# A change to a kernel

A Trainium2 kernel in raw Bass. Each change is traced through the code before it is run; then its result is given, and at the end why.

## The inputs

The reference program's inputs, by name, type and shape:

~~~text
L0_attn_hidden_states: float32 [8, 512, 256]
L0_attn_in_proj_w: float32 [1024, 256]
L0_attn_conv_w: float32 [512, 4]
L0_attn_conv_b: float32 [512]
L0_attn_x_proj_w: float32 [48, 512]
L0_attn_dt_proj_w: float32 [512, 16]
L0_attn_dt_proj_b: float32 [512]
L0_attn_A_log: float32 [512, 16]
L0_attn_D: float32 [512]
L0_attn_out_proj_w: float32 [256, 512]
L0_ffn_gate_w: float32 [16, 256]
L0_ffn_sgate_w: float32 [1, 256]
L0_ffn_w13: float32 [16, 352, 256]
L0_ffn_w2: float32 [16, 256, 176]
L0_ffn_shared_gate_up_w: float32 [1408, 256]
L0_ffn_shared_down_w: float32 [256, 704]
L1_attn_proj_in_w: float32 [256, 256]
L1_attn_proj_in_b: float32 [256]
L1_attn_proj_out_w: float32 [256, 256]
L1_attn_proj_out_b: float32 [256]
L1_attn_A: float32 [256, 16]
L1_attn_B_w: float32 [16, 256]
L1_attn_C_w: float32 [256, 16]
L1_attn_D_param: float32 [256]
L1_ffn_gate_kernel: float32 [256, 8]
L1_ffn_w0_kernel: float32 [8, 256, 512]
L1_ffn_w1_kernel: float32 [8, 256, 512]
L1_ffn_wo_kernel: float32 [8, 512, 256]
~~~

## The kernel

This version passes the check below. Parts that the changes do not touch are left out, as marked.

~~~python
from collections import namedtuple
from contextlib import ExitStack
import numpy as np
# ... lines 4 to 9 stand in the diff
AX = mybir.AxisListType
P = 128
BATCH, L, D = 8, 512, 256
KD = D // P
DI, CONV, NST, RANK = 512, 4, 16, 16
CB = DI // P
XD = RANK + 2 * NST
E0, K0, I0, IS = 16, 4, 176, 704
E1, K1, I1 = 8, 2, 512
# ... lines 19 to 25 stand in the diff
UM = GROUPS * CB
US = GROUPS * KD
PS = US // KD
BC_RING, DA_RING, H_RING, W_RING = 4, 2, 4, 4
EPART = 32
PARAMS = [("w_in", KD * 2 * DI), ("w_x", CB * XD), ("w_out", CB * D), ("w_dt", DI), ("c_w", D),
          ("w_pin", KD * D), ("w_pout", KD * D), ("w_b", KD * NST), ("gate0", KD * (E0 + 1)),
# ... lines 33 to 47 left out
Y_LAG = 3
DVE_C = 4
Done = namedtuple("Done", "front back ssm f0 f1")
# ... lines 51 to 56 left out
BACK = [("unit", u) for u in range(UM + Y_LAG)] + [("out", m) for m in range(KD + 1)] + [
# ... lines 58 to 61 left out
def spread(tiles, *parts):
    plan = [[] for _ in range(tiles)]
    for d, pieces, lo, hi in parts:
        for i, (name, n) in enumerate(pieces):
            plan[lo + i * (hi - lo) // len(pieces)].append((d, name, n))
    return plan
class Steps:
# ... lines 69 to 71 left out
        self.start, self.base, self.n = self.n, self.n + (i - 1) * self.per_row, 0
    def behind(self):
        assert self.n == self.per_row, self.n
        self.base, self.n = self.start + (BATCH - 3) * self.per_row, 0
# ... lines 76 to 82 stand in the diff
        def ps(name, shape):
            return ctx.enter_context(nc.psum_tensor(name, shape, F32))
        def sem(name):
            return ctx.enter_context(nc.semaphore(name))
# ... lines 87 to 98 left out
        before = cols("before", a=E0)
        sel_sb = sb("sel_sb", [3 * EPART, T0 + E1, P], BF16)
        mean_w = sb("mean_w", [P, P])
        eps_b = sb("eps_b", [P, 1])
# ... lines 103 to 112 left out
        y = sb("y", [P, CB, L])
        z_act = sb("z_act", [P, CB, L])
        x_dbl = sb("x_dbl", [XD, L])
        b_bc = sb("b_bc", [P, BC_RING, NS, L])
# ... lines 117 to 130 stand in the diff
        pre_f = sb("pre_f", [P, KD, L])
        sq_f = sb("sq_f", [P, KD, L])
        rstd_f = sb("rstd_f", [P, L])
        coef_parts = sb("coef_parts", [3 * EPART, L], BF16)
# ... lines 135 to 137 left out
        logits = sb("logits", [P, TT, E0 + 1])
        prob = sb("prob", [P, TT, E0 + 1])
        coef = sb("coef", [P, TT, E0 + 1])
        rank = sb("rank", [P, TT, E0])
# ... lines 142 to 159 stand in the diff
        bc_stored, dl_stored = sem("bc_stored"), sem("dl_stored")
        b_loaded = [sem(f"b_loaded{i}") for i in range(BC_RING)]
        c_loaded = [sem(f"c_loaded{i}") for i in range(BC_RING)]
        softplus_log = sem("softplus_log")
        delta_done, u_done = sem("delta_done"), sem("u_done")
        da_done, bx_done, scanned = sem("da_done"), sem("bx_done"), sem("scanned")
        hc_done, y_added = sem("hc_done"), sem("y_added")
        paired, reduced = sem("paired"), sem("reduced")
        y_gated = sem("y_gated")
        squared, rstd_done = sem("squared"), sem("rstd_done")
        x_ready = [sem(f"x{i}_ready") for i in (1, 2, 3)]
        s_log, s_delta, ssm_pre = sem("s_log"), sem("s_delta"), sem("ssm_pre")
        w_loaded = [sem(f"w_loaded{i}") for i in range(W_RING)]
        side_filled, side_drained = sem("side_filled"), sem("side_drained")
        shifted, prob_done, coef_done = sem("shifted"), sem("prob_done"), sem("coef_done")
        gu_filled, tanh_g_done, gu_drained = sem("gu_filled"), sem("tanh_g_done"), sem("gu_drained")
        tile_done = sem("tile_done")
        out_drained = sem("out_drained")
        norm_filled, norm_drained = sem("norm_filled"), sem("norm_drained")
        squared_f, rstd_f_done = sem("squared_f"), sem("rstd_f_done")
        out_ready, out_stored = sem("out_ready"), sem("out_stored")
        def ffn_count(d, per_tile, extra=0):
            return d.f0 * (T0 * per_tile + extra) + d.f1 * (T1 * per_tile + extra)
# ... lines 183 to 186 left out
        def filled(d, j, ssm=False):
# ... lines 188 to 192 left out
        def count(n):
            if isinstance(n, int):
                return max(n, 0)
            assert n.min_val > 0, n
            return n
        def counts(eng, *values):
            return [n if isinstance(n, int) else eng.to_reg(n) for n in map(count, values)]
        def schedule(eng, piece, head=None, tile=None, norm=None, steps=None):
            def slot(layer, d, former, parts):
# ... lines 202 to 204 left out
                for t in range(TILES[layer]):
                    if tile:
                        tile(layer, d, t)
                    for dd, name, n in plan[t]:
                        piece(dd, name, n)
            def alone(layer, d):
                if norm:
# ... lines 212 to 219 stand in the diff
            alone(0, first)
            piece(Done(2, 1, 0, 1, 0), *BACK[-1])
            slot(0, second, None, [(second, SSM, 0, SSM_END), (second._replace(ssm=1), FRONT, SSM_END, T0)])
            def ffn1_and_scan(i):
                d = Done(i + 2, i + 1, i, i + 1, i - 1)
                slot(1, d, (0, d._replace(f0=i)), [(d, BACK[:UM + Y_LAG], 0, T1 - TAIL),
                                                   (d, BACK[UM + Y_LAG:], T1 - TAIL, T1)])
            def ffn0_and_ssm(i, front):
                d = Done(i + 2, i + 2, i, i + 1, i)
                slot(0, d, (1, d._replace(f1=i - 1)), [(d, SSM, 0, SSM_END),
                                                       (d._replace(ssm=i + 1), front, SSM_END, T0)])
# ... lines 231 to 250 left out
        def _(sp):
            sp.dma_start(par[:], params).then_inc(par_loaded, 16)
            sp.dma_start(sel_sb[:], sel).then_inc(par_loaded, 16)
            def load_x(d):
# ... lines 255 to 257 left out
                sp.wait_ge(x_ready[0], count(d.back))
                sp.dma_start(x_in[:], xT[:, :, bass.ds(at, L)]).then_inc(x_loaded, 16)
# ... lines 260 to 262 left out
            def load_bc(d, g):
                slot, former = g % BC_RING, g - BC_RING
                used = 0 if former < 0 else (former // 2) * 2 * CB + 2 * CB - 1 + former % 2
                bc_stored_n, bx_done_n = counts(sp, 16 * (d.back + 1), units(d, used))
                sp.wait_ge(bc_stored, bc_stored_n)
                sp.wait_ge(bx_done, bx_done_n)
                sp.dma_start(b_bc[:, slot], rows_of(bc_dram[0:NST, :], g)).then_inc(b_loaded[slot], 16)
                x_ready_n, y_added_n = counts(sp, d.ssm, d.back * UM + used)
                sp.wait_ge(x_ready[2], x_ready_n)
                sp.wait_ge(y_added, y_added_n)
                sp.dma_start(c_bc[:, slot], rows_of(bc_dram[NST:2 * NST, :], g)).then_inc(c_loaded[slot], 16)
            def load_delta(d, g):
                slot, former = g % BC_RING, g - BC_RING
                dl_stored_n, bx_done_n = counts(sp, 16 * (d.ssm + 1), units(d, max(KD * (former + 1), 0)))
                sp.wait_ge(dl_stored, dl_stored_n)
                sp.wait_ge(bx_done, bx_done_n)
# ... lines 279 to 285 stand in the diff
                    at = sp.snap(at)
                sp.wait_ge(out_ready, count(d.f1 + 1))
                sp.dma_start(out[:, :, bass.ds(at, L)], pre_f[:]).then_inc(out_stored, 16)
# ... lines 289 to 294 stand in the diff
                elif name == "unit" and n in (2 * CB + Y_LAG - 1, 4 * CB + Y_LAG - 1):
                    g = BC_RING + 2 * (n // (2 * CB) - 1)
                    load_bc(d, g)
                    load_bc(d, g + 1)
                elif name == "s_unit" and n == 0:
                    for g in range(BC_RING):
                        load_delta(d, g)
# ... lines 302 to 307 stand in the diff
                    store(former[1])
            def tile(layer, d, t):
                if t + W_RING - 1 < TILES[layer]:
                    load_weights(layer, d, t + W_RING - 1)
            def norm(layer, d):
                if layer:
                    store(d)
            schedule(sp, piece, head, tile, norm)
            sp.wait_ge(out_stored, 16 * (BATCH + 1))
# ... lines 317 to 327 stand in the diff
                if u == 0:
# ... lines 329 to 337 stand in the diff
                    pool.wait_ge(reduced, count(d.ssm * PS + u // KD - 1))
                else:
                    pool.wait_ge(y_added, count(d.back * UM + u - H_RING + 1))
                nc.gpsimd.tensor_tensor(h_buf[:, u % H_RING], src.to_broadcast([P, NS, L]),
                                        b_bc[:, g % BC_RING], ALU.mult).then_inc(bx_done, 1)
            def times_c(d, u):
                g, _ = mixer_unit(u)
                pool.wait_ge(scanned, count(units(d, u + 1)))
                pool.wait_ge(c_loaded[g % BC_RING], count(16 * (d.back * (GROUPS // BC_RING) + g // BC_RING + 1)))
                h = h_buf[:, u % H_RING]
                nc.gpsimd.tensor_tensor(h, h, c_bc[:, g % BC_RING], ALU.mult).then_inc(hc_done, 1)
            def piece(d, name, n):
                if name == "unit":
                    if n < UM:
                        scan_input(d, n, False)
                    if 1 <= n <= UM and not on_dve(n - 1):
                        times_c(d, n - 1)
                elif name == "s_unit" and n < US:
                    scan_input(d, n, True)
            schedule(pool, piece)
        @block.scalar
        def _(act):
# ... lines 360 to 364 left out
            nc.scalar.activation(neg_a[:], a_log, ACT.Exp).then_inc(prep_act, 1)
            nc.scalar.activation(decay[:], a_s, ACT.Exp, scale=-1.0).then_inc(prep_act, 1)
            act.wait_ge(prep_pool, 1)
            act.wait_ge(prep_dve, 3)
            def conv_input(d, m):
                act.wait_ge(mix_filled, count(filled(d, F_X + m)))
                act.wait_ge(conv_done, count(d.front * CB + m - 1))
                nc.scalar.copy(x_pad[:, m % 2, CONV - 1:], mix_ps[:]).then_inc(mix_drained, 1)
# ... lines 373 to 376 left out
            def rows_out(d):
                act.wait_ge(mix_filled, count(filled(d, F_XP)))
                act.wait_ge(bc_stored, count(16 * d.front))
                nc.scalar.copy(x_dbl[:], mix_ps[0:XD, :]).then_inc(mix_drained, 1)
                act.wait_ge(mix_drained, count(drained(d, F_XP + 1)))
                act.wait_ge(y_added, count(d.back * UM))
                act.dma_start(bc_dram, x_dbl[RANK:XD, :]).then_inc(bc_stored, 16)
            def delta_in(d, m):
                act.wait_ge(mix_filled, count(filled(d, F_DT + m)))
                act.wait_ge(da_done, count(d.back * UM))
                nc.scalar.activation(delta[:, m], mix_ps[:], ACT.Identity,
                                     bias=dt_b[:, m:m + 1]).then_inc(mix_drained, 1)
            def softplus(d):
                act.wait_ge(mix_drained, count(drained(d, F_DT + CB)))
                link(nc.scalar.activation(y[:], delta[:], ACT.Abs))
                link(nc.scalar.activation(y[:], y[:], ACT.Exp, scale=-1.0))
                nc.scalar.activation(y[:], y[:], ACT.Ln, bias=1.0).then_inc(softplus_log, 1)
            def z_in(d, m):
                act.wait_ge(mix_filled, count(filled(d, F_Z + m)))
                act.wait_ge(silu_done, count(d.front * 2 * CB + CB + m - 1))
                nc.scalar.activation(tanh_m[:, m % 2], mix_ps[:], ACT.Tanh, scale=0.5).then_inc(tanh_done, 1)
                nc.scalar.activation(z_act[:, m], mix_ps[:], ACT.Copy, scale=0.5).then_inc(mix_drained, 1)
            def decays(d, u):
                g, c = mixer_unit(u)
                act.wait_ge(delta_done, count(d.back + 1))
                act.wait_ge(scanned, count(units(d, u - DA_RING + 1)))
                for j in range(NS):
                    last = nc.scalar.activation(d_a[:, u % DA_RING, j, 1:L], delta[:, c, 1:L], ACT.Exp,
                                                scale=neg_a[:, c, g * NS + j:g * NS + j + 1])
# ... lines 406 to 417 stand in the diff
                act.wait_ge(mix_drained, count(drained(d, S_DL + 1)))
# ... lines 419 to 426 stand in the diff
                        conv_tanh(d, n - 1)
                elif name == "x_proj":
                    rows_out(d)
                elif name == "dt":
                    delta_in(d, n)
                elif name == "softplus":
                    softplus(d)
                elif name == "z" and n < CB:
                    z_in(d, n)
                elif name == "unit" and n < UM:
                    decays(d, n)
                elif name == "b_mean":
                    square(drained(d, B_MEAN + 1))
                elif name == "b_var":
                    inv_std(filled(d, B_VAR), drained(d, B_VAR + 1))
                elif name == "xp":
                    act.wait_ge(mix_filled, count(filled(d, S_XP + n, True)))
                    act.wait_ge(y_added, count(d.back * UM))
                    nc.scalar.activation(xp[:, n], mix_ps[:], ACT.Identity,
                                         bias=b_pin[:, n:n + 1]).then_inc(mix_drained, 1)
                elif name == "s_delta":
                    ssm_delta(d)
                elif name == "s_plus":
                    act.wait_ge(s_delta, count(d.ssm + 1))
                    act.wait_ge(bx_done, count(units(d)))
                    act.dma_start(dl_dram, sp_d).then_inc(dl_stored, 16)
                elif name == "c_y" and n == 0:
                    act.wait_ge(reduced, count((d.ssm + 1) * PS))
                    nc.scalar.copy(h_sum, mix_ps[0:NST, :]).then_inc(mix_drained, 1)
                elif name == "s_out":
                    act.wait_ge(mix_filled, count(filled(d, S_PO + n, True)))
                    nc.scalar.activation(pre[:, n], mix_ps[:], ACT.Identity,
                                         bias=b_pout[:, n:n + 1]).then_inc(mix_drained, 1)
                elif name == "s_mean":
                    square(drained(d, S_MEAN + 1))
                elif name == "s_var":
                    inv_std(filled(d, S_VAR, True), drained(d, S_VAR + 1))
            def gate_tanh(layer, d, t):
                act.wait_ge(gu_filled, count(ffn_count(d, 1) + t + 1))
                act.wait_ge(gu_drained, count(ffn_count(d, 1) + t - 1))
                nc.scalar.activation(tanh_g[:, t % 2], gate_ps[t % 2][:], ACT.Tanh,
                                     scale=0.5).then_inc(tanh_g_done, 1)
            def norm_square(n):
                act.wait_ge(norm_drained, count(2 * n - 1))
                nc.scalar.activation(sq_f[:], pre_f[:], ACT.Square).then_inc(squared_f, 1)
            def norm_inv_std(n):
                act.wait_ge(norm_filled, count(2 * n))
                nc.scalar.activation(rstd_f[:], out_ps[1][:], ACT.Ln, bias=eps_b[:]).then_inc(norm_drained, 1)
                act.wait_ge(norm_drained, count(2 * n))
# ... lines 476 to 481 stand in the diff
                nc.scalar.activation(prob[:, :, 0:e], coef[:, :, 0:e], ACT.Exp).then_inc(prob_done, 1)
                if former:
                    norm_square(d.f0 + d.f1)
                gate_tanh(layer, d, 0)
                if former:
                    norm_inv_std(d.f0 + d.f1)
# ... lines 488 to 490 left out
            def norm(layer, d):
                norm_square(d.f0 + d.f1 + 1)
                norm_inv_std(d.f0 + d.f1 + 1)
            schedule(act, piece, head, tile, norm, steps)
        @block.vector
        def _(dve):
# ... lines 497 to 511 left out
            def on_blocks(a):
                return a.rearrange("p (a l) -> p a l", a=1).to_broadcast([P, KD, L])
            def flat(a):
                return a.rearrange("p a l -> p (a l)")
            def convolve(d, m):
                mix_drained_n, silu_done_n = counts(dve, drained(d, F_X + m + 1), d.front * 2 * CB + m - 1)
                dve.wait_ge(mix_drained, mix_drained_n)
# ... lines 519 to 527 left out
            def conv_silu(d, m):
# ... lines 529 to 533 left out
                nc.vector.scalar_tensor_tensor(xu[:, m], tanh_m[:, m % 2], 1.0, half_x[:, m % 2],
                                               ALU.add, ALU.mult).then_inc(silu_done, 1)
            def delta_and_u(d):
# ... lines 537 to 542 left out
                for m in range(CB):
                    last = nc.vector.tensor_scalar(y[:, m], xu[:, m], d_m[:, m:m + 1], None, ALU.mult)
                link(last)
                nc.vector.tensor_tensor(xu[:], xu[:], delta[:], ALU.mult).then_inc(u_done, 1)
            def z_silu(d, m):
                tanh_done_n, mix_drained_n = counts(dve, d.front * 2 * CB + CB + m + 1, drained(d, F_Z + m + 1))
                dve.wait_ge(tanh_done, tanh_done_n)
                dve.wait_ge(mix_drained, mix_drained_n)
                nc.vector.scalar_tensor_tensor(z_act[:, m], tanh_m[:, m % 2], 1.0, z_act[:, m],
                                               ALU.add, ALU.mult).then_inc(silu_done, 1)
            def scan(d, u):
# ... lines 554 to 557 left out
                nc.vector.tensor_tensor_scan(h, flat(d_a[:, u % DA_RING]), h, 0.0,
                                             ALU.mult, ALU.add).then_inc(scanned, 1)
            def add_y(d, u):
                g, c = mixer_unit(u)
                h = h_buf[:, u % H_RING]
                if on_dve(u):
# ... lines 564 to 567 left out
                    nc.vector.tensor_tensor(h, h, c_bc[:, g % BC_RING], ALU.mult).then_inc(dve_step, 1)
                    product, former = counts(dve, steps.next(), d.back * UM + u)
                    dve.wait_ge(dve_step, product)
                else:
                    product, former = counts(dve, pool_c(d, u), d.back * UM + u)
                    dve.wait_ge(hc_done, product)
                dve.wait_ge(y_added, former)
                for j in range(NS):
                    last = nc.vector.tensor_tensor(y[:, c], y[:, c], h[:, j], ALU.add)
                    if j < NS - 1:
                        link(last)
                last.then_inc(y_added, 1)
            def gate_y(d):
                y_added_n, silu_done_n = counts(dve, (d.back + 1) * UM, (d.back + 1) * 2 * CB)
                dve.wait_ge(y_added, y_added_n)
                dve.wait_ge(silu_done, silu_done_n)
                nc.vector.tensor_tensor(y[:], y[:], z_act[:], ALU.mult).then_inc(y_gated, 1)
            def residual(d, m):
                dve.wait_ge(mix_filled, count(filled(d, B_OUT + m)))
                nc.vector.tensor_tensor(pre[:, m], mix_ps[:], x_in[:, m], ALU.add).then_inc(mix_drained, 1)
            def center(mean_filled, signal, n):
# ... lines 589 to 600 stand in the diff
                for j in range(NS):
                    s = g * NS + j
                    last = nc.vector.tensor_tensor_scan(h[:, j], decay[:, c, s:s + 1].to_broadcast([P, L]),
                                                        h[:, j], 0.0, ALU.mult, ALU.add)
                last.then_inc(scanned, 1)
                if c == KD - 1:
# ... lines 607 to 613 stand in the diff
                        conv_silu(d, n - 1)
                elif name == "u_y":
                    delta_and_u(d)
                elif name == "z" and n >= 1:
                    z_silu(d, n - 1)
                elif name == "unit":
                    if n >= Y_LAG:
                        add_y(d, n - Y_LAG)
                    if n < UM:
                        scan(d, n)
                elif name == "out":
                    if n == 0:
                        gate_y(d)
                    else:
                        residual(d, n - 1)
                elif name == "b_mean":
                    center(filled(d, B_MEAN), mix_drained, drained(d, B_OUT + KD))
                elif name == "b_norm":
                    scale(d, xs[0], x_ready[0])
                elif name == "s_plus":
                    dve.wait_ge(s_log, count(d.ssm + 1))
                    nc.vector.scalar_tensor_tensor(sp_d, sp_v, 0.0, sp_a, ALU.max, ALU.add).then_inc(s_delta, 1)
                elif name == "s_unit" and 1 <= n <= US:
                    ssm_scan(d, n - 1)
                elif name == "c_y":
                    dve.wait_ge(mix_filled, count(filled(d, S_YC + n, True)))
                    nc.vector.scalar_tensor_tensor(ys[:, n], xp[:, n], d_s[:, n:n + 1], mix_ps[:],
# ... lines 641 to 647 stand in the diff
                    scale(d, xs[2], x_ready[2])
            def router(layer, d):
                n = d.f0 + d.f1
                e, k = (E1, K1) if layer else (E0, K0)
# ... lines 652 to 658 left out
                nc.vector.tensor_tensor(coef[:, :, 0:e], lg, top[:].rearrange("p (t a) -> p t a", a=1).to_broadcast(
                    [P, TT, e]), ALU.subtract).then_inc(shifted, 1)
                gt, eq = (flat(a[:])[:, 0:TT * e * e].rearrange("p (t i j) -> p t i j", t=TT, i=e)
# ... lines 662 to 680 left out
                nc.vector.scalar_tensor_tensor(
                    cf, cf, 0.5, inv[:].rearrange("p (t a) -> p t a", a=1).to_broadcast([P, TT, e]),
                    ALU.mult, ALU.mult).then_inc(coef_done, 1)
            def split_coef(layer, d):
# ... lines 685 to 692 left out
                nc.vector.tensor_tensor(coef_parts[2 * EPART:2 * EPART + width, :], r, md,
                                        ALU.subtract).then_inc(side_drained, 1)
            def gate_up(layer, d, t):
                dve.wait_ge(tanh_g_done, count(ffn_count(d, 1) + t + 1))
                silu2 = tanh_g[:, t % 2]
                nc.vector.scalar_tensor_tensor(silu2, silu2, 1.0, gate_ps[t % 2][:],
                                               ALU.add, ALU.mult).then_inc(dve_step, 1)
# ... lines 700 to 702 left out
                nc.vector.tensor_tensor(gated_u[:, t % 2], up_ps[t % 2][:], silu2, ALU.mult).then_inc(
                    gu_drained, 1)
            def weight_hidden(layer, d, t):
# ... lines 706 to 710 left out
                nc.vector.tensor_tensor(hid[:, t % 2], side_ps[:], gated_u[:, t % 2], ALU.mult).then_inc(
                    side_drained, 1)
            def ffn_residual(layer, d):
                tile_done_n, out_stored_n = counts(dve, ffn_count(d, 1) + TILES[layer], 16 * (d.f1 + 1))
                dve.wait_ge(tile_done, tile_done_n)
                dve.wait_ge(out_stored, out_stored_n)
                for m in range(KD):
                    last = nc.vector.tensor_tensor(pre_f[:, m], out_ps[m][:], xs[2 * layer][:, m], ALU.add)
                last.then_inc(out_drained, 1)
            def norm_center(n):
# ... lines 721 to 723 left out
                nc.vector.tensor_tensor(pre_f[:], pre_f[:], on_blocks(out_ps[0][:]),
                                        ALU.subtract).then_inc(norm_drained, 1)
            def norm_scale(layer, n, ssms):
                rstd_f_done_n, ssm_pre_n = counts(dve, n, ssms)
                dve.wait_ge(rstd_f_done, rstd_f_done_n)
                dve.wait_ge(ssm_pre, ssm_pre_n)
                dst, ready = (pre_f, out_ready) if layer else (xs[1], x_ready[1])
                nc.vector.tensor_tensor(dst[:], pre_f[:], on_blocks(rstd_f[:]), ALU.mult).then_inc(ready, 1)
# ... lines 732 to 737 stand in the diff
                split_coef(layer, d)
                gate_up(layer, d, 0)
                if former:
                    norm_scale(former[0], d.f0 + d.f1, d.ssm)
# ... lines 742 to 745 left out
            def norm(layer, d):
                n = d.f0 + d.f1 + 1
# ... lines 748 to 750 left out
            schedule(dve, piece, head, tile, norm, steps)
        @block.tensor
        def _(pe):
            pe.wait_ge(par_loaded, 32)
            pe.wait_ge(prep_pool, 1)
            def project(w, lo, src, blocks, rows=P):
                for k in range(blocks):
                    last = nc.tensor.matmul(mix_ps[0:rows, :], w[:, k, lo:lo + rows], src[:, k],
                                            start=(k == 0), stop=(k == blocks - 1))
                return last
            def mean(src, bank):
                for k in range(KD):
                    last = nc.tensor.matmul(bank[:], mean_w[:], src[:, k], start=(k == 0), stop=(k == KD - 1))
                return last
            def reduce_pair(d, p):
                pe.wait_ge(paired, count(d.ssm * PS + p + 1))
                for j in range(NS):
                    s = p * NS + j
                    last = nc.tensor.matmul(mix_ps[0:NST, :], onecol[:, NST - 1 - s:2 * NST - 1 - s],
                                            h_buf[:, (KD * p + KD - 1) % H_RING, j], start=(s == 0),
                                            stop=(s == NST - 1))
                last.then_inc(reduced, 1)
            def piece(d, name, n):
                if name == "in" and n < CB:
                    pe.wait_ge(mix_drained, count(drained(d, F_X + n)))
                    pe.wait_ge(x_loaded, count(16 * (d.front + 1)))
                    project(w_in, n * P, x_in, KD).then_inc(mix_filled, 1)
                elif name == "x_proj":
                    pe.wait_ge(mix_drained, count(drained(d, F_XP)))
                    pe.wait_ge(silu_done, count(d.front * 2 * CB + CB))
                    project(w_x, 0, xu, CB, XD).then_inc(mix_filled, 1)
                elif name == "dt":
                    pe.wait_ge(mix_drained, count(drained(d, F_DT + n)))
                    nc.tensor.matmul(mix_ps[:], w_dt[0:RANK, n * P:(n + 1) * P], x_dbl[0:RANK, :],
                                     start=True, stop=True).then_inc(mix_filled, 1)
                elif name == "z" and n < CB:
                    pe.wait_ge(mix_drained, count(drained(d, F_Z + n)))
                    project(w_in, DI + n * P, x_in, KD).then_inc(mix_filled, 1)
                elif name == "out" and n < KD:
                    pe.wait_ge(mix_drained, count(drained(d, B_OUT + n)))
                    pe.wait_ge(y_gated, count(d.back + 1))
                    project(w_out, n * P, y, CB).then_inc(mix_filled, 1)
                elif name == "b_mean":
                    pe.wait_ge(mix_drained, count(drained(d, B_MEAN)))
                    mean(pre, mix_ps).then_inc(mix_filled, 1)
                elif name == "b_var":
                    pe.wait_ge(mix_drained, count(drained(d, B_VAR)))
                    pe.wait_ge(squared, count(d.back + d.ssm + 1))
                    mean(sq, mix_ps).then_inc(mix_filled, 1)
                elif name == "xp":
                    pe.wait_ge(mix_drained, count(drained(d, S_XP + n)))
                    pe.wait_ge(x_ready[1], count(d.ssm + 1))
                    project(w_pin, n * P, xs[1], KD).then_inc(mix_filled, 1)
                elif name == "s_delta":
                    pe.wait_ge(mix_drained, count(drained(d, S_DL)))
                    project(w_b, 0, xp, KD, NST).then_inc(mix_filled, 1)
                elif name == "s_unit" and n >= KD + 1 and n % KD == 1:
                    if n == KD + 1:
                        pe.wait_ge(mix_drained, count(drained(d, S_H)))
                    reduce_pair(d, n // KD - 1)
                elif name == "c_y":
                    pe.wait_ge(mix_drained, count(drained(d, S_YC + n)))
                    nc.tensor.matmul(mix_ps[:], c_w[0:NST, n * P:(n + 1) * P], h_sum,
                                     start=True, stop=True).then_inc(mix_filled, 1)
                elif name == "s_out":
                    pe.wait_ge(mix_drained, count(drained(d, S_PO + n)))
                    project(w_pout, n * P, ys, KD).then_inc(mix_filled, 1)
                elif name == "s_mean":
                    pe.wait_ge(mix_drained, count(drained(d, S_MEAN)))
                    pe.wait_ge(ssm_pre, count(d.ssm + 1))
                    mean(pre, mix_ps).then_inc(mix_filled, 1)
                elif name == "s_var":
                    pe.wait_ge(mix_drained, count(drained(d, S_VAR)))
                    pe.wait_ge(squared, count(d.back + d.ssm + 1))
# ... lines 825 to 844 stand in the diff
                last.then_inc(tile_done, 1)
            def spread_coef(layer, d, t):
                pe.wait_ge(side_drained, count(side_count(d) + 2 + t))
                which = T0 + t // (I1 // P) if layer else t
                nc.tensor.matmul(side_ps[:], sel_sb[:, which], coef_parts[:], start=True,
                                 stop=True).then_inc(side_filled, 1)
            def norm_mean(n):
                pe.wait_ge(out_drained, count(n))
                mean(pre_f, out_ps[0]).then_inc(norm_filled, 1)
            def norm_var(n):
                pe.wait_ge(squared_f, count(n))
                mean(sq_f, out_ps[1]).then_inc(norm_filled, 1)
            def head(layer, d, former):
                x, width = xs[2 * layer], E1 if layer else E0 + 1
                pe.wait_ge(x_ready[2 * layer], count((d.f1 if layer else d.f0) + 1))
                pe.wait_ge(side_drained, count(side_count(d)))
                for tt in range(TT):
                    for k in range(KD):
                        last = nc.tensor.matmul(side_ps[:, tt * width:(tt + 1) * width],
                                                x[:, k, tt * P:(tt + 1) * P], gates[layer][:, k],
                                                start=(k == 0), stop=(k == KD - 1))
                last.then_inc(side_filled, 1)
# ... lines 867 to 869 left out
                pe.wait_ge(coef_done, count(d.f0 + d.f1 + 1))
                pe.wait_ge(side_drained, count(side_count(d) + 1))
                for tt in range(TT):
                    last = nc.tensor.matmul(side_ps[0:width, tt * P:(tt + 1) * P], coef[:, tt, 0:width], ident,
                                            start=True, stop=True)
                last.then_inc(side_filled, 1)
# ... lines 876 to 891 left out
def kernel(**inputs):
# ... lines 893 to 904 left out
    before = np.broadcast_to(np.tril(np.ones((E0, E0), np.float32), -1).reshape(1, -1), (P, E0 * E0))
    gate0 = np.concatenate([a["L0_ffn_gate_w"], a["L0_ffn_sgate_w"]], 0).T
    values = {
# ... lines 908 to 912 left out
        "ident": np.eye(P, dtype=np.float32), "onecol": onecol, "conv_w": rows(a["L0_attn_conv_w"], CB),
# ... lines 914 to 916 left out
        "a_s": rows(a["L1_attn_A"], KD), "d_s": rows(a["L1_attn_D_param"][:, None], KD), "before": before,
    }
    params = np.concatenate([values[name] for name, _ in PARAMS], 1)
    def hidden_tiles(gate, up, dn, tiles):
# ... lines 921 to 927 stand in the diff
                        np.concatenate([w13[:, I0:].reshape(-1, D), sgu[IS:]], 0).T,
                        np.concatenate([w2.transpose(0, 2, 1).reshape(-1, D), sdn.T], 0), T0)
# ... lines 930 to 936 stand in the diff
            unit = t * P + i
            expert = unit // I0 if unit < E0 * I0 else E0
            sel[[expert, EPART + expert, 2 * EPART + expert], t, i] = 1.0
    for e in range(E1):
        sel[[e, EPART + e, 2 * EPART + e], T0 + e, :] = 1.0
    sel = sel.astype(mybir.dt.np(BF16))
    xT = np.ascontiguousarray(a["L0_attn_hidden_states"].reshape(BATCH * L, D).T)
    nc = bacc.Bacc("TRN2", target_bir_lowering=False, num_devices=1)
# ... lines 945 to 952 stand in the diff
~~~

## The check

Each version is built for the chip and then run in the instruction-level simulator with its race detector on. The run must end, and the outputs must be finite and agree with the reference within bounds. A version can fail by a data race, a semaphore race, a deadlock, NaN or inf, wrong values, a read of memory that it has not written, or a refusal by the build. The simulator fills memory that was never written with NaN and refuses most reads of bytes that still belong to an earlier tile. The race detector takes semaphore waits and drains, with what follows from them, as order. Queue order serves between TensorE's matmuls and transposes, except in the row-tile case below; on another engine it does not order a compute instruction's write after an earlier compute instruction's read, whatever the distance. It also counts as data races, when nothing orders them, two engines on one PSUM bank and 32-partition quadrant, reads included; two matmuls from different row tiles of one tiling mode into one bank and quadrant; and two Pool instructions in which different Q7 cores both read or both write the same 16 partitions, the cores being counted from each operand's start partition. A wait on an engine's compute instruction covers its earlier compute instructions. Most reads of SBUF or PSUM bytes last written under another tensor's name are refused, padding included.

## Change 1, to the kernel above

~~~diff
--- before.py
+++ after.py
@@ -4,6 +4,7 @@
 import concourse.bass as bass
 from concourse import mybir
 F32 = mybir.dt.float32
+F32R = mybir.dt.float32r
 BF16 = mybir.dt.bfloat16
 ALU = mybir.AluOpType
 ACT = mybir.ActivationFunctionType
@@ -19,7 +20,8 @@
 T0 = -(-(E0 * I0 + IS) // P)
 T1 = E1 * I1 // P
 TILES = (T0, T1)
-TW = 4 * P + D
+GU = 2 * D
+SPLITS = (T0 + T1) // 2
 EPS = 1e-5
 NS = 2
 GROUPS = NST // NS
@@ -76,7 +78,7 @@
     def next(self):
         self.n += 1
         return self.base + self.n
-def build(nc, xT, params, sel, ffn_w, out):
+def build(nc, xT, params, sel, gu_w, down_w, out):
     with ExitStack() as ctx:
         def sb(name, shape, dt=F32):
             return ctx.enter_context(nc.sbuf_tensor(name, shape, dt))
@@ -117,14 +119,14 @@
         c_bc = sb("c_bc", [P, BC_RING, NS, L])
         d_a = sb("d_a", [P, DA_RING, NS, L])
         h_buf = sb("h_buf", [P, H_RING, NS, L])
-        pre = sb("pre", [P, KD, L])
-        sq = sb("sq", [P, KD, L])
-        rstd = sb("rstd", [P, L])
+        pre, sq, rstd = h_buf[:, 0], h_buf[:, 1], h_buf[:, 2, 0]
         assert NS == KD
         xp, ys = c_bc[:, 0], c_bc[:, 1]
         sp_v, sp_a, sp_d, h_sum = (c_bc[0:NST, 2 + i // NS, i % NS] for i in range(4))
         xs = [sb(f"x{i}", [P, KD, L]) for i in (1, 2, 3)]
-        w_ring = sb("w_ring", [P, W_RING, TW])
+        gu_ring = sb("gu_ring", [P, W_RING, 2, GU], F32R)
+        down_ring = sb("down_ring", [P, W_RING, D])
+        x_parts = sb("x_parts", [P, 2, KD, L], F32R)
         tanh_g = sb("tanh_g", [P, 2, L])
         gated_u = sb("gated_u", [P, 2, L])
         hid = sb("hid", [P, 2, L])
@@ -142,18 +144,24 @@
         top = sb("top", [P, TT])
         inv = sb("inv", [P, TT])
         greater, equal = gated_u, hid
+        raw = [a[:].rearrange("p a (b l) -> p a b l", b=1) for a in (pre_f, sq_f)]
         gate_ps = [ps(f"gate_ps{i}", [P, L]) for i in range(2)]
         up_ps = [ps(f"up_ps{i}", [P, L]) for i in range(2)]
         side_ps = ps("side_ps", [P, L])
         out_ps = [ps(f"out_ps{i}", [P, L]) for i in range(KD)]
         mix_ps = ps("mix_ps", [P, L])
         bc_dram = nc.dram_tensor("bc_scratch", [2 * NST, L], F32, kind="Internal").ap()
+        gu_dram = nc.dram_tensor("gu_split", [T0 + T1, P, 2, GU], F32, kind="Internal").ap()
         dl_dram = nc.dram_tensor("dl_scratch", [NST, L], F32, kind="Internal").ap()
         par_loaded = sem("par_loaded")
         prep_act = sem("prep_act")
         prep_dve = sem("prep_dve")
         prep_pool = sem("prep_pool")
         act_step, dve_step = sem("act_step"), sem("dve_step")
+        raw_loaded = [sem(f"raw_loaded{i}") for i in range(2)]
+        w_high, w_low = sem("w_high"), sem("w_low")
+        split_stored = [sem(f"split_stored{i}") for i in range(2)]
+        x_high, x_low = sem("x_high"), sem("x_low")
         x_loaded = sem("x_loaded")
         mix_filled, mix_drained = sem("mix_filled"), sem("mix_drained")
         conv_done, tanh_done, silu_done = sem("conv_done"), sem("tanh_done"), sem("silu_done")
@@ -212,8 +220,11 @@
                     norm(layer, d)
             for name, n in FRONT:
                 piece(Done(0, 0, 0, 0, 0), name, n)
-            for name, n in BACK:
+            splits = [("split", j) for j in range(SPLITS + 1)]
+            for k, (name, n) in enumerate(BACK):
                 piece(Done(1, 0, 0, 0, 0), name, n)
+                for what in splits[k:k + 1]:
+                    piece(Done(1, 0, 0, 0, 0), *what)
             first, second = Done(2, 2, 0, 0, 0), Done(2, 2, 0, 1, 0)
             slot(0, first, None, [(Done(1, 1, 0, 0, 0), FRONT, 0, 7),
                                   (Done(2, 1, 0, 0, 0), BACK[:-1], 7, T0)])
@@ -279,7 +290,18 @@
                 sp.dma_start(b_bc[:, slot], rows_of(dl_dram, g)).then_inc(b_loaded[slot], 16)
             def load_weights(layer, d, t):
                 sp.wait_ge(tile_done, count(ffn_count(d, 1) + t - W_RING + 1))
-                sp.dma_start(w_ring[:, t % W_RING], ffn_w[layer * T0 + t]).then_inc(w_loaded[t % W_RING], 16)
+                slot = t % W_RING
+                sp.dma_start(gu_ring[:, slot].bitcast(F32), gu_dram[layer * T0 + t]).then_inc(w_loaded[slot], 16)
+                sp.dma_start(down_ring[:, slot], down_w[layer * T0 + t]).then_inc(w_loaded[slot], 16)
+            def load_raw(j):
+                sp.wait_ge(w_low, count(j - 1))
+                sp.dma_start(raw[j % 2], gu_w[2 * j:2 * j + 2].rearrange("t p (b l) -> p t b l", b=1)).then_inc(
+                    raw_loaded[j % 2], 16)
+            def store_split(j):
+                sp.wait_ge(w_low, j + 1)
+                half = j % 2
+                sp.dma_start(gu_dram[2 * j:2 * j + 2].rearrange("t p h n -> p t h n"),
+                             gu_ring[:, 2 * half:2 * half + 2].bitcast(F32)).then_inc(split_stored[half], 16)
             def store(d):
                 at = d.f1 * L
                 if not isinstance(at, int):
@@ -289,6 +311,11 @@
             def piece(d, name, n):
                 if (name, n) == ("in", 0):
                     load_x(d)
+                elif name == "split":
+                    if n < SPLITS:
+                        load_raw(n)
+                    if n >= 1:
+                        store_split(n - 1)
                 elif (name, n) == ("z", CB):
                     for g in range(BC_RING):
                         load_bc(d, g)
@@ -302,6 +329,9 @@
                 elif name == "s_unit" and n % KD == 1 and n > KD and BC_RING + n // KD - 1 < GROUPS:
                     load_delta(d, BC_RING + n // KD - 1)
             def head(layer, d, former):
+                if isinstance(d.f0, int) and d.f0 == 0:
+                    for half in range(2):
+                        sp.wait_ge(split_stored[half], 16 * (SPLITS // 2))
                 for t in range(W_RING - 1):
                     load_weights(layer, d, t)
                 if former and former[0]:
@@ -317,11 +347,10 @@
         @block.gpsimd
         def _(pool):
             nc.gpsimd.memset(mean_w[:], 1.0 / D)
-            nc.gpsimd.memset(eps_b[:], EPS)
+            nc.gpsimd.memset(eps_b[:], EPS).then_inc(out_stored, 16)
             nc.gpsimd.memset(x_pad[:, :, 0:CONV - 1], 0.0)
             nc.gpsimd.memset(d_a[:, :, :, 0:1], 0.0)
             nc.gpsimd.memset(coef_parts[:], 0.0).then_inc(prep_pool, 1)
-            nc.gpsimd.memset(sq_f[:, :, 0:1], 0.0).then_inc(out_stored, 16)
             def scan_input(d, u, ssm):
                 g, c = (u // KD, u % KD) if ssm else mixer_unit(u)
                 src = xp[:, c:c + 1] if ssm else xu[:, c:c + 1]
@@ -329,9 +358,11 @@
                     if ssm:
                         pool.wait_ge(mix_drained, count(drained(d, KD)))
                         pool.wait_ge(y_added, count(d.back * UM))
+                        pool.wait_ge(x_ready[0], count(d.back))
                     else:
                         pool.wait_ge(u_done, count(d.back + 1))
                         pool.wait_ge(reduced, count(d.ssm * PS))
+                        pool.wait_ge(x_ready[2], count(d.ssm))
                 pool.wait_ge(b_loaded[g % BC_RING],
                              count(16 * ((d.back + d.ssm) * (GROUPS // BC_RING) + g // BC_RING + 1)))
                 if ssm:
@@ -406,12 +437,12 @@
                 last.then_inc(da_done, 1)
             def square(centered):
                 act.wait_ge(mix_drained, count(centered))
-                nc.scalar.activation(sq[:], pre[:], ACT.Square).then_inc(squared, 1)
+                nc.scalar.activation(sq, pre, ACT.Square).then_inc(squared, 1)
             def inv_std(variance, n):
                 act.wait_ge(mix_filled, count(variance))
-                nc.scalar.activation(rstd[:], mix_ps[:], ACT.Ln, bias=eps_b[:]).then_inc(mix_drained, 1)
+                nc.scalar.activation(rstd, mix_ps[:], ACT.Ln, bias=eps_b[:]).then_inc(mix_drained, 1)
                 act.wait_ge(mix_drained, count(n))
-                nc.scalar.activation(rstd[:], rstd[:], ACT.Exp, scale=-0.5).then_inc(rstd_done, 1)
+                nc.scalar.activation(rstd, rstd, ACT.Exp, scale=-0.5).then_inc(rstd_done, 1)
             def ssm_delta(d):
                 act.wait_ge(mix_filled, count(filled(d, S_DL)))
                 nc.scalar.copy(sp_v, mix_ps[0:NST, :]).then_inc(mix_drained, 1)
@@ -419,8 +450,15 @@
                 link(nc.scalar.activation(sp_a, sp_v, ACT.Abs))
                 link(nc.scalar.activation(sp_a, sp_a, ACT.Exp, scale=-1.0))
                 nc.scalar.activation(sp_a, sp_a, ACT.Ln, bias=1.0).then_inc(s_log, 1)
+            def split_high(j):
+                act.wait_ge(raw_loaded[j % 2], 16 * (j // 2 + 1))
+                act.wait_ge(split_stored[j % 2], 16 * (j // 2))
+                half = 2 * (j % 2)
+                nc.scalar.activation(gu_ring[:, half:half + 2, 0:1], raw[j % 2], ACT.Copy).then_inc(w_high, 1)
             def piece(d, name, n):
-                if name == "in":
+                if name == "split" and n < SPLITS:
+                    split_high(n)
+                elif name == "in":
                     if n < CB:
                         conv_input(d, n)
                     if n >= 1:
@@ -476,6 +514,9 @@
                 nc.scalar.activation(rstd_f[:], rstd_f[:], ACT.Exp, scale=-0.5).then_inc(rstd_f_done, 1)
             def head(layer, d, former):
                 e = E1 if layer else E0
+                act.wait_ge(x_ready[2 * layer], count((d.f1 if layer else d.f0) + 1))
+                act.wait_ge(gu_filled, count(ffn_count(d, 1)))
+                nc.scalar.activation(x_parts[:, 0], xs[2 * layer][:], ACT.Copy).then_inc(x_high, 1)
                 act.wait_ge(shifted, count(d.f0 + d.f1 + 1))
                 if layer == 0:
                     nc.scalar.activation(prob[:, :, E0:], logits[:, :, E0:], ACT.Tanh, scale=0.5)
@@ -589,12 +630,12 @@
                 mix_filled_n, signal_n = counts(dve, mean_filled, n)
                 dve.wait_ge(mix_filled, mix_filled_n)
                 dve.wait_ge(signal, signal_n)
-                nc.vector.tensor_tensor(pre[:], pre[:], on_blocks(mix_ps[:]), ALU.subtract).then_inc(mix_drained, 1)
+                nc.vector.tensor_tensor(pre, pre, on_blocks(mix_ps[:]), ALU.subtract).then_inc(mix_drained, 1)
             def scale(d, dst, ready):
                 rstd_done_n, out_drained_n = counts(dve, d.back + d.ssm + 1, d.f0 + d.f1)
                 dve.wait_ge(rstd_done, rstd_done_n)
                 dve.wait_ge(out_drained, out_drained_n)
-                nc.vector.tensor_tensor(dst[:], pre[:], on_blocks(rstd[:]), ALU.mult).then_inc(ready, 1)
+                nc.vector.tensor_tensor(dst[:], pre, on_blocks(rstd), ALU.mult).then_inc(ready, 1)
             def ssm_scan(d, u):
                 h, g, c = h_buf[:, u % H_RING], u // KD, u % KD
                 dve.wait_ge(bx_done, count(units(d, u + 1)))
@@ -607,7 +648,13 @@
                     dve.wait_ge(scanned, count(units(d, u + 1)))
                     nc.vector.tensor_tensor(h, h, h_buf[:, (u - 1) % H_RING], ALU.add).then_inc(paired, 1)
             def piece(d, name, n):
-                if name == "in":
+                if name == "split" and n < SPLITS:
+                    dve.wait_ge(w_high, n + 1)
+                    half = 2 * (n % 2)
+                    high = gu_ring[:, half:half + 2, 0:1].bitcast(F32)
+                    nc.vector.tensor_tensor(gu_ring[:, half:half + 2, 1:2], raw[n % 2], high,
+                                            ALU.subtract).then_inc(w_low, 1)
+                elif name == "in":
                     if n < CB:
                         convolve(d, n)
                     if n >= 1:
@@ -641,7 +688,7 @@
                                                    ALU.mult, ALU.add).then_inc(mix_drained, 1)
                 elif name == "s_mean":
                     dve.wait_ge(mix_drained, count(drained(d, S_PO + KD)))
-                    nc.vector.scalar_tensor_tensor(flat(pre[:]), flat(xs[1][:]), 2.0, flat(pre[:]),
+                    nc.vector.scalar_tensor_tensor(flat(pre), flat(xs[1][:]), 2.0, flat(pre),
                                                    ALU.mult, ALU.add).then_inc(ssm_pre, 1)
                     center(filled(d, S_MEAN, True), ssm_pre, d.ssm + 1)
                 elif name == "s_norm":
@@ -732,6 +779,9 @@
             def head(layer, d, former):
                 if former:
                     ffn_residual(*former)
+                dve.wait_ge(x_high, count(d.f0 + d.f1 + 1))
+                nc.vector.tensor_tensor(x_parts[:, 1], xs[2 * layer][:], x_parts[:, 0].bitcast(F32),
+                                        ALU.subtract).then_inc(x_low, 1)
                 router(layer, d)
                 if former:
                     norm_center(d.f0 + d.f1)
@@ -825,20 +875,24 @@
                     mean(sq, mix_ps).then_inc(mix_filled, 1)
             def gate_and_up(layer, d, t):
                 slots = d.f0 * (T0 // W_RING) + d.f1 * (T1 // W_RING) + t // W_RING + 1
-                pe.wait_ge(w_loaded[t % W_RING], count(16 * slots))
+                pe.wait_ge(w_loaded[t % W_RING], count(32 * slots))
                 pe.wait_ge(gu_drained, count(ffn_count(d, 1) + t - 1))
-                w, x = w_ring[:, t % W_RING], xs[2 * layer]
+                if t == 0:
+                    pe.wait_ge(x_low, count(d.f0 + d.f1 + 1))
+                high, low = gu_ring[:, t % W_RING, 0], gu_ring[:, t % W_RING, 1]
                 for which, bank in ((0, gate_ps[t % 2]), (1, up_ps[t % 2])):
                     for k in range(KD):
                         lo = (which * KD + k) * P
-                        last = nc.tensor.matmul(bank[:], w[:, lo:lo + P], x[:, k], start=(k == 0),
-                                                stop=(k == KD - 1))
+                        for w, part in ((high, 0), (high, 1), (low, 0)):
+                            last = nc.tensor.matmul(bank[:], w[:, lo:lo + P], x_parts[:, part, k],
+                                                    start=(k == 0 and w is high and part == 0),
+                                                    stop=(k == KD - 1 and w is low))
                 last.then_inc(gu_filled, 1)
             def down(layer, d, t):
                 pe.wait_ge(side_drained, count(side_count(d) + 3 + t))
                 if t == 0:
                     pe.wait_ge(norm_drained, count(2 * (d.f0 + d.f1)))
-                w = w_ring[:, t % W_RING, 4 * P:]
+                w = down_ring[:, t % W_RING]
                 for m in range(KD):
                     last = nc.tensor.matmul(out_ps[m][:], w[:, m * P:(m + 1) * P], hid[:, t % 2],
                                             start=(t == 0), stop=(t == TILES[layer] - 1))
@@ -921,7 +975,7 @@
         pad = tiles * P - gate.shape[1]
         g, u = (np.pad(w, ((0, 0), (0, pad))).reshape(KD, P, tiles, P).transpose(2, 1, 0, 3).reshape(
             tiles, P, KD * P) for w in (gate, up))
-        return np.concatenate([g, u, np.pad(dn, ((0, pad), (0, 0))).reshape(tiles, P, D)], 2)
+        return np.concatenate([g, u], 2), np.pad(dn, ((0, pad), (0, 0))).reshape(tiles, P, D)
     w13, w2 = a["L0_ffn_w13"], a["L0_ffn_w2"]
     sgu, sdn = a["L0_ffn_shared_gate_up_w"], a["L0_ffn_shared_down_w"]
     ffn0 = hidden_tiles(np.concatenate([w13[:, :I0].reshape(-1, D), sgu[:IS]], 0).T,
@@ -930,7 +984,7 @@
     ffn1 = hidden_tiles(a["L1_ffn_w0_kernel"].transpose(1, 0, 2).reshape(D, -1),
                         a["L1_ffn_w1_kernel"].transpose(1, 0, 2).reshape(D, -1),
                         a["L1_ffn_wo_kernel"].reshape(-1, D), T1)
-    ffn_w = np.ascontiguousarray(np.concatenate([ffn0, ffn1], 0))
+    gu_w, down_w = (np.ascontiguousarray(np.concatenate(w, 0)) for w in zip(ffn0, ffn1))
     sel = np.zeros((3 * EPART, T0 + E1, P), np.float32)
     for t in range(T0):
         for i in range(P):
@@ -945,8 +999,9 @@
     x_d = nc.dram_tensor("xT", [D, BATCH * L], F32, kind="ExternalInput").ap()
     p_d = nc.dram_tensor("params", [P, NPAR], F32, kind="ExternalInput").ap()
     s_d = nc.dram_tensor("sel", list(sel.shape), BF16, kind="ExternalInput").ap()
-    w_d = nc.dram_tensor("ffn_w", list(ffn_w.shape), F32, kind="ExternalInput").ap()
+    g_d = nc.dram_tensor("gu_w", list(gu_w.shape), F32, kind="ExternalInput").ap()
+    w_d = nc.dram_tensor("down_w", list(down_w.shape), F32, kind="ExternalInput").ap()
     o_d = nc.dram_tensor("outT", [D, BATCH * L], F32, kind="ExternalOutput").ap()
-    build(nc, x_d.rearrange("(k p) n -> p k n", p=P), p_d, s_d, w_d, o_d.rearrange("(k p) n -> p k n", p=P))
-    res = run_bass_kernel_spmd(nc, [{"xT": xT, "params": params, "sel": sel, "ffn_w": ffn_w}], core_ids=[0])
+    build(nc, x_d.rearrange("(k p) n -> p k n", p=P), p_d, s_d, g_d, w_d, o_d.rearrange("(k p) n -> p k n", p=P))
+    res = run_bass_kernel_spmd(nc, [{"xT": xT, "params": params, "sel": sel, "gu_w": gu_w, "down_w": down_w}], core_ids=[0])
     return np.ascontiguousarray(res.results[0]["outT"].T).reshape(BATCH, L, D)
~~~

### Trace

1. Hunks in order.
- `F32R` is added. `GU` = 512 and `SPLITS` = (28+32)//2 = 30.
- `build` takes `gu_w, down_w`.
- `pre`, `sq`, `rstd` become views of `h_buf` slots 0, 1 and 2.
- `w_ring` becomes `gu_ring` (F32R, high and low halves) plus `down_ring`; `x_parts` is new.
- `raw` views `pre_f` and `sq_f`; `gu_dram` is new DRAM scratch; seven semaphores are new.
- `schedule` puts 31 `split` pieces into the first BACK.
- SP gets two loads per weight slot, `load_raw`, `store_split` and a wait in `head`.
- Pool: `out_stored` is signalled by the `eps_b` memset, the `sq_f` memset goes, and two `x_ready` waits are added.
- ACT gets `split_high` and an `x_parts` copy; DVE gets the low parts.
- PE does three F32R products and waits for 32 per slot.
- The host splits the weight arrays.

2. Trip counts. BACK starts with 35 `unit` pieces, so `splits[k:k + 1]` attaches split 0 to unit 0 and split 30 to unit 30. All 31 are emitted. At n=30 only SP acts (`store_split(29)`). ACT and DVE test `n < SPLITS`, and no other branch of theirs as printed bears that name.

3. Does the split pipeline order its buffers? Trip 0: `load_raw(0)` waits for `count(-1)` = 0 and fills `pre_f`. ACT waits raw_loaded[0]>=16 and writes `gu_ring[:, 0:2, 0:1]`. DVE waits w_high>=1 and writes `1:2`. SP stores after w_low>=1.
Trip 14: `load_raw(14)` waits w_low>=13, so split 12, the former user of `raw[0]`, is done on both ACT and DVE. ACT waits split_stored[0]>=112, which is the seven stores 0, 2, ..., 12.
Trip 29: ACT waits raw_loaded[1]>=240 and split_stored[1]>=224. Each of these semaphores has one DMA in flight. The Trainium skill's DMA page warns against two DMAs sharing one with partial counts; the gates exclude that here.

4. Can SP block the chain? At `split` n, SP issues load n and then waits w_low>=n. That needs splits up to n-1, whose loads are out. ACT's split n-1 needs store n-3, issued at SP's piece n-2. At unit 10 SP calls `load_bc` for g=4 and 5, with y_added needed up to 8. DVE reaches `add_y(7)` in its unit 10, after split 9, whose raw load precedes SP's unit 10. No cycle.

5. Shapes. `raw` is [P,2,1,512]; `gu_w[2j:2j+2]` rearranged is [P,2,1,512]; `gu_ring[:, half:half + 2, 0:1]` is the same. Store source and destination are both [P,2,2,512], and `half` gives slots 0-1 or 2-3 on all three engines. ACT and DVE access only SBUF here, with 4-byte dtypes. The DMAs bitcast to F32, so neither side differs in dtype and the HWDGE cast ban does not apply. Whether the builder objects to F32R matmul operands last written by such a DMA is not stated by the Trainium skill; this stays a small refusal risk.

6. Is `gu_dram` complete before the weight loads? The first `head` has f0=0 and waits 16*15 = 240 on each half. Indices 0..29 give 15 stores per half, 60 tiles = T0+T1. The same wait frees the ring slots from the store reads before the loads overwrite them. DVE's reads of `high` end before w_low, for which those stores waited.

7. Weights at run time. Each slot gets two increments of 16; PE waits `32 * slots`, the complete total. Layer 0 uses 28/4 = 7 trips per slot, layer 1 uses 8, as in `slots`. A new load waits for `tile_done` of tile t-4, so no third DMA can fill the count early. `down` reads `down_ring` after the same tile's `gate_and_up` wait.

8. Do `pre_f` and `sq_f` reach their old use safely? DVE read `raw[0]` at split 28 and later writes `pre_f` in `ffn_residual`. Queue order on DVE does not order a write after a read. However, that function waits `tile_done`: PE waited on w_loaded, SP loaded after the stores, and the stores waited on w_low. ACT's `norm_square` writes `sq_f` after `norm_drained`, which comes from DVE behind the same chain. The removed memset wrote one column that `norm_square` overwrites in full; its 16 on `out_stored` moves to `eps_b`, so `16 * (d.f1 + 1)` and `16 * (BATCH + 1)` still add up. `prep_pool` still covers `eps_b`.

9. Aliasing into `h_buf`, mixer side. Does `residual` overwrite slot 0 while unit 28 still uses it? `gate_y` waits y_added = (back+1)*32, then y_gated leads to PE's `out` and mix_filled, which `residual` awaits. Every scan, Pool product and DVE add is therefore finished. ACT's `sq` (slot 1) and `rstd` (slot 2) follow on the same chain.

10. Next writer of those slots. SSM unit 0 on Pool waits `x_ready[0]` >= d.back. For `second`, back=2, met by the b_norm `piece(Done(2, 1, 0, 1, 0), *BACK[-1])` issued earlier. x_ready follows `scale`, which follows rstd_done, ACT's `inv_std`, and PE's read of `sq`. Later units sit behind that wait on Pool.
Row 2's mixer after row 1's has no SSM between, and `x_ready[2]` >= 0 passes at once. Is that write unordered with row 1's `scale`? Pool also waits `u_done` >= 2, and DVE issues row 2's `delta_and_u` after row 1's b_norm; a wait covers earlier instructions. Closed.

11. SSM side. `s_out` on ACT writes slot 0 after mix_filled of `s_out`. PE got there through `c_y`, ACT's `h_sum` copy, `reduced` at (ssm+1)*8, and hence `paired`. The paired adds read slots 0 and 2, and PE reads slots 1 and 3; all are complete. In the loop, mixer unit 0 waits `x_ready[2]` >= d.ssm. `count` asserts a positive minimum, and the adjacent `count(d.ssm * PS)` needs the same sign, so it builds. Between the first slot's `BACK[:-1]` and its b_norm no unit piece runs, so `pre` survives.

12. `x_parts`. ACT waits x_ready and gu_filled >= ffn_count(d,1), so all earlier matmuls on it are finished. DVE waits x_high = f0+f1+1 and writes part 1; PE waits x_low at t=0, and later tiles follow in order. Later `scale` writes to `xs[0]` or `xs[2]` wait for out_drained, behind tile_done, behind x_low. This orders both the ACT and the DVE read.

13. Can the new head waits cycle? DVE runs `ffn_residual(former)`, then x_high, then `router`. ACT needs only x_ready and finished gate/up products. PE's router matmuls need neither `x_high` nor `x_low`. PE lines 867-869 are left out; PE's later `coef_done` wait already depends on DVE passing `ffn_residual`, but the exact place of `gate_and_up(0)` is unseen. No printed line makes a cycle.

14. Products. Per bank and k the order is high·x_high, high·x_low, low·x_high. Start fires only for k=0, `w is high`, part 0; stop at k=1 with low. Each bank holds one group, so has_written is cleared once. The dropped low·low term is second order. Host `lo` = (which*2+k)*128 matches `concatenate([g, u], 2)`, 512 wide.

15. Space. The rings go from 12288 to 16384+4096 bytes, `x_parts` adds 8192, and the dropped tensors return 4096+4096+2048. Net growth is 6144 bytes per partition. The total cannot be formed, since allocations are left out, but the kernel is large, so some refusal risk stays.

16. Weighing. Every printed path closes. The riskiest access is Pool's first write into `h_buf[:, 0]` after `scale` has read `pre`. After a mixer row's `scale` it is closed by `pool.wait_ge(x_ready[0], count(d.back))`, and by u_done for mixer rows. Remaining doubt is the build: SBUF space and F32R operand rules. The forecast is a pass.

Verdict before the run: it passes the check (chance of passing: 76 in 100).

### Result

The version passed the check.

## Why change 1 passed

A near version failed with a data race:

~~~text
RaceCondition: Single-core race (core 0)
WRITE(sq_f) without proper synchronization with prior op WRITE(sq_f) which is Pool instruction #10, but this WRITE is only synchronized with Pool instructions through #9. The current op is SDMA packets on HWDGE queue of SP (qSPDynamicHW) engines 0,1,2,3,4,5,6,7,8,9,10,11,12,13,14,15 (#12 on engine 0).
Prior Instruction I-1399 :  PL Memset out=[dt.float32@sq_f_set:[[1024, 128], [512, 2]]] mode=Const constant=0  update:S[out_stored]+=16
[cut]
~~~

From that version to this one:

~~~diff
--- before.py
+++ after.py
@@ -348,9 +348,8 @@
         def _(pool):
             nc.gpsimd.memset(mean_w[:], 1.0 / D)
-            nc.gpsimd.memset(eps_b[:], EPS)
+            nc.gpsimd.memset(eps_b[:], EPS).then_inc(out_stored, 16)
             nc.gpsimd.memset(x_pad[:, :, 0:CONV - 1], 0.0)
             nc.gpsimd.memset(d_a[:, :, :, 0:1], 0.0)
             nc.gpsimd.memset(coef_parts[:], 0.0).then_inc(prep_pool, 1)
-            nc.gpsimd.memset(sq_f[:, :, 0:1], 0.0).then_inc(out_stored, 16)
             def scan_input(d, u, ssm):
                 g, c = (u // KD, u % KD) if ssm else mixer_unit(u)
~~~

The riskiest place is `load_raw(1)`: SP's DMA fills `raw[1]`, a view of `sq_f`, and its own wait is only `sp.wait_ge(w_low, count(j - 1))`, which is 0 at j = 1.

In the near version Pool also wrote `sq_f`, with `nc.gpsimd.memset(sq_f[:, :, 0:1], 0.0).then_inc(out_stored, 16)`, after the `coef_parts` memset that signals `prep_pool`. The message names that memset, I-1399, as Pool #10, and an SP queue DMA ordered only through Pool #9. That DMA is likely `load_raw(1)`, and #9 is the `coef_parts` memset. `out_stored` is first awaited by DVE in `ffn_residual`, far later. The zeros could therefore land on loaded weights.

Here the memset is gone, and the `eps_b` memset carries the 16, so `16 * (d.f1 + 1)` still adds up. `eps_b` stays covered by `prep_pool`.

In the kernel before the change the same memset was safe. There the printed writer of `sq_f` was `norm_square`, behind `ffn_residual`, which waits `out_stored`.

The deciding rule is the check's: two writes of the same bytes need order from semaphore waits or drains, except where queue order serves between TensorE's matmuls and transposes. The message applies it. Harm on a chip was not run and is not shown: the memset comes directly after Pool #9, behind which the DMA is already ordered.

The trace in hindsight. Step 8 decided it, though only partly. It saw the removed memset and the moved increment, but tested `sq_f` against `norm_square` alone. It did not ask whether that memset would have been ordered before `load_raw(1)`.

Step 1 is false in "seven semaphores are new": there are eight (two `raw_loaded`, two `split_stored`, `w_high`, `w_low`, `x_high`, `x_low`).

Steps 10 and 11 lean on the contents of FRONT and the tail of BACK, which are left out. Step 13 left the PE head open because its lines are left out. The pass settles the doubts on space, on F32R operands written through a bitcast DMA, and on that head, as far as the check goes.

To carry over. When a buffer gains a new early writer through an alias, check each older initializing write of it, and whether its semaphore is awaited before the new writer or only much later.
